# A change to a kernel

A Trainium2 kernel in raw Bass. Each change is traced through the code before it is run; then its result is given, and at the end why.

## The inputs

The reference program's inputs, by name, type and shape:

~~~text
L0_attn_x: float32 [16, 256, 128]
L0_attn_W_kv: float32 [128, 32]
L0_attn_g_kv: float32 [32]
L0_attn_W_kdec: float32 [32, 128]
L0_attn_W_vdec: float32 [32, 128]
L0_attn_W_q: float32 [128, 64]
L0_attn_W_qdec: float32 [64, 128]
L0_attn_W_krope: float32 [128, 512]
L0_attn_W_qrope: float32 [64, 512]
L0_attn_W_o: float32 [128, 128]
L0_ffn_router_w: float32 [128, 8]
L0_ffn_router_b: float32 [8]
L0_ffn_routed_w1: float32 [8, 128, 64]
L0_ffn_routed_w3: float32 [8, 128, 64]
L0_ffn_routed_w2: float32 [8, 64, 128]
L0_ffn_shared_w1: float32 [2, 128, 64]
L0_ffn_shared_w3: float32 [2, 128, 64]
L0_ffn_shared_w2: float32 [2, 64, 128]
L1_attn_Wq: float32 [128, 128]
L1_attn_Wk: float32 [128, 128]
L1_attn_Wv: float32 [128, 128]
L1_attn_Wo: float32 [128, 128]
L1_attn_rel_emb: float32 [32, 16]
L1_ffn_gate_w: float32 [8, 128]
L1_ffn_gate_b: float32 [8]
L1_ffn_w1: float32 [8, 512, 128]
L1_ffn_b1: float32 [8, 512]
L1_ffn_w2: float32 [8, 128, 512]
L1_ffn_b2: float32 [8, 128]
L2_attn_Wq: float32 [128, 256]
L2_attn_Wk: float32 [128, 256]
L2_attn_Wv: float32 [128, 256]
L2_attn_Wo: float32 [256, 128]
L2_ffn_gamma_light: float32 [128]
L2_ffn_wq_light: float32 [128, 512]
L2_ffn_wkv_light: float32 [128, 1024]
L2_ffn_wo_light: float32 [512, 128]
L2_ffn_q_routing_token: float32 [128]
L2_ffn_kv_routing_token: float32 [128]
L2_ffn_gamma_heavy: float32 [128]
L2_ffn_wq_heavy: float32 [128, 512]
L2_ffn_wkv_heavy: float32 [1024, 128]
L2_ffn_wo_heavy: float32 [512, 128]
L3_attn_Wqkv_w: float32 [3072, 128]
L3_attn_Wqkv_b: float32 [3072]
L3_attn_Wo_w: float32 [128, 1024]
L3_attn_Wo_b: float32 [128]
L3_attn_ghost: float32 [16]
L3_ffn_index_b: int32 [256]
L3_ffn_index_t: int32 [256]
L3_ffn_sw1: float32 [64, 128]
L3_ffn_sb1: float32 [64]
L3_ffn_sw2: float32 [64, 128]
L3_ffn_sb2: float32 [64]
L3_ffn_sw3: float32 [128, 64]
L3_ffn_sb3: float32 [128]
L3_ffn_s_ln_g: float32 [64]
L3_ffn_s_ln_b: float32 [64]
L3_ffn_sg_w: float32 [1, 128]
L3_ffn_sg_b: float32 [1]
L3_ffn_eg_w: float32 [8, 128]
L3_ffn_eg_b: float32 [8]
L3_ffn_exp_bias: float32 [8]
L3_ffn_ew1: float32 [8, 64, 128]
L3_ffn_eb1: float32 [8, 64]
L3_ffn_ew2: float32 [8, 64, 128]
L3_ffn_eb2: float32 [8, 64]
L3_ffn_ew3: float32 [8, 128, 64]
L3_ffn_eb3: float32 [8, 128]
L3_ffn_sel_ln_g: float32 [64]
L3_ffn_sel_ln_b: float32 [64]
~~~

## The kernel

This version passes the check below. Parts that the changes do not touch are left out, as marked.

~~~python
import math
from contextlib import ExitStack
import numpy as np
import concourse.bass as bass
from concourse import mybir
ALU = mybir.AluOpType
ACT = mybir.ActivationFunctionType
AX = mybir.AxisListType
F32 = mybir.dt.float32
U32 = mybir.dt.uint32
P = 128
BATCH, SEQ, DM = 16, 256, 128
TILES = BATCH * SEQ // P
# ... lines 14 to 16 left out
CREDIT = 1
BANK = 512
W_COLS = (5760, 8864)
def rope_tables(dim, heads_rows, content, scale, through=1.0):
# ... lines 21 to 26 left out
    two = np.concatenate([np.zeros((content, SEQ), np.float32), s], 0)
# ... lines 28 to 38 left out
def shape_constants():
# ... lines 40 to 51 left out
    logk = np.zeros((P, 1), np.float32)
    logk[0:BATCH] = np.log(np.float32(144.0))
    logk[BATCH:2 * BATCH] = np.log(np.float32(256.0))
    before = np.concatenate([(c < q), (c < q + P)], 1).astype(np.float32)
# ... lines 56 to 61 left out
        ("content40", np.tile(np.pad(np.tile(np.arange(40) < 8, 3), (0, P - 120)).astype(np.float32), (P, 1))),
# ... lines 63 to 78 left out
STAGED = {"rope40q": 0, "content40": 0, "rope40k": 0, "gaterows": 1, "rope8q": 2, "rope8k": 2, "bucket": 2, "future": 2, "before": 5}
class Core:
    def __init__(self, nc, ctx, dram):
# ... lines 82 to 88 stand in the diff
        self.W = [ctx.enter_context(nc.sbuf_tensor(f"W{i}", [P, W_COLS[i]], F32)) for i in range(2)]
        self.bank = [ctx.enter_context(nc.psum_tensor(f"bank{i}", [P, BANK], F32)) for i in range(8)]
# ... lines 91 to 93 left out
    def const(self, name, rows=P):
        if name in STAGED:
            return weight(self, STAGED[name], name)[0:rows, :]
        a, n = self.at[name]
        return self.cst[0:rows, a:a + n]
# ... lines 99 to 147 left out
def counter(start):
    total = [start]
# ... lines 150 to 157 left out
def normalize_stage(core, ctx, n, first=False, last=False, unit=False, next_weights=()):
    nc, X, XT = core.nc, core.X, core.XT
# ... lines 160 to 162 left out
    LOADS = 4 if first else 0
    BY_ACT = 5
    credited = []
    sem = lambda s: new_sem(core, ctx, f"n{n}_{s}", credited)
    with ExitStack() as mem:
# ... lines 168 to 170 left out
        normed = mem.enter_context(nc.sbuf_tensor(f"n{n}_unit", [P, TILES, DM], F32)) if unit else X
# ... lines 172 to 175 left out
        ident = core.const("ident")
        block = mem.enter_context(nc.Block())
        @block.sync
        def _(sp):
            give_credit(sp, credited)
            if first:
                sp.dma_start(core.cst[:, :], core.dram["consts"]).then_inc(core.consts_in, 16)
                x = core.dram["x"].rearrange("(t p) d -> p t d", p=P)
                for k in range(LOADS):
                    part = slice(k * TILES // LOADS, (k + 1) * TILES // LOADS)
# ... lines 186 to 260 left out
        self.hps = P // self.dvp
# ... lines 262 to 268 left out
def attention_stage(core, ctx, n, hd, steps, epilogue, setup=None, moments=True,
                    next_weights=(), head_bias=False, ghost=None, weights_of=None):
    nc, X, XT = core.nc, core.X, core.XT
    wk = n if weights_of is None else weights_of
    H, dv, dvp, hps, slots, keys, units = hd.H, hd.dv, hd.dvp, hd.hps, hd.slots, hd.keys, hd.units
    U = len(units)
    LT, LV = (3, 5) if U >= 8 else (2, 3)
    LE = LV - 1 if hd.two_banks else LV
# ... lines 277 to 279 left out
    credited = []
    sem = lambda s: new_sem(core, ctx, f"a{n}_{s}", credited)
    mem = ExitStack()
    sb = lambda s, shape, dt=F32: mem.enter_context(nc.sbuf_tensor(f"a{n}_{s}", shape, dt))
    with mem:
        mem.callback(retire, core, credited)
# ... lines 286 to 292 stand in the diff
        B["v"] = [sb(f"v{i}", [P, 2, H, dvp]) for i in range(2)]
        masked = hd.causal
        R = 4
        sm = [sb(f"sm{i}", [P, BANK]) for i in range(R)] if masked else None
# ... lines 297 to 301 left out
        rx = sb("rx", [P, H, dvp])
        rt = sb("rt", [P, slots, P])
        on = sb("on", [P, slots, P])
        B["bias"] = sb("bias", [P, H, SEQ]) if head_bias else None
        S = {}
        for s in ("x_copied", "step_mm", "step_out", "k_spread", "k_out", "scores", "masked", "probs", "turned", "turned_out0",
                  "turned_out1", "values", "recip", "repeated", "rep_turned", "rep_out", "normed", "projected",
                  "residual", "stats", "aggregated", "v_zero", "ghosted",
                  "rope_added", "epilogue", "moments_kept"):
            S[s] = sem(s)
        steps.alloc(sb, sem, B, S)
        B["stat"] = sb("stat", [P, 6])
        B["mv"] = sb("mv", [P, 2])
        epilogue.alloc(sb, B)
        if head_bias:
            bias_setup_stage(core, ctx, B["bias"][:, :, :])
        ident = core.const("ident")
        causal = core.const("causal")
        hmask = core.const(f"heads{hd.D}")
# ... lines 321 to 331 stand in the diff
            while h < h0 + nh:
                c = h // hd.hpc
# ... lines 334 to 351 left out
        def in_pair(i, s):
            return not (isinstance(i, int) and i == BATCH // 2)
        def ending(i, s, lag):
            return [e for e in range(-4, 4) if end_of(e) == s - lag and lagging(i, s, lag)]
# ... lines 356 to 361 left out
        def _(pe):
            pe.wait_ge(core.weights_in[wk], loaded_count(wk))
            def scores(i, s):
                b, u = divmod(s % (2 * U), U)
                qt, h0, nh = units[u]
                k0, kw = keys[qt]
                read = S["masked"] if masked else S["probs"]
# ... lines 369 to 375 stand in the diff
                    rows = hd.rows(c)
                    mm = pe.matmul(sbank[s % 2][:, (h - h0) * kw:(h - h0 + m) * kw],
# ... lines 378 to 380 left out
            def turn(i, s):
# ... lines 382 to 385 left out
                for j in range(4):
                    mm = pe.transpose(tbank[s % 2][:, j * P:(j + 1) * P], pr[s % R][:, j * P:(j + 1) * P], ident)
                mm.then_inc(S["turned"], 1)
            def values(i, s):
                b, u = divmod(s % (2 * U), U)
# ... lines 391 to 396 stand in the diff
                nb = kw // P
                for h in range(h0, h0 + nh):
                    slot, j = divmod(h, hps)
                    ob = obank[slot // 4] if hd.two_banks else obank[qt]
                    o = ob[j * dvp:(j + 1) * dvp, (slot % 4) * P:(slot % 4 + 1) * P]
                    for kb in range(nb):
                        col = ((h - h0) * nb + kb) * P
                        mm = pe.matmul(o, B["v"][b][:, k0 // P + kb, h, :], pt[s % R][:, col:col + P],
                                       start=(kb == 0), stop=(kb == nb - 1))
                mm.then_inc(S["values"], 1)
            def epi_turn(i, e):
                for r in range(EW):
                    ne = (4 * i + e) * EW + r
                    if r == 0:
                        pe.wait_ge(S["repeated"], 4 * i + e + 1 + CREDIT)
                        pe.wait_ge(S["residual"], 4 * i + e + CREDIT)
                    pe.wait_ge(S["rep_out"], ne + CREDIT)
                    for j in range(4):
                        mm = pe.transpose(EPI[:, j * P:(j + 1) * P],
                                          rx[:, (r * 4 + j) * hps:(r * 4 + j + 1) * hps, :].rearrange("p a b -> p (a b)"),
                                          ident)
                    mm.then_inc(S["rep_turned"], 1)
            def epi_project(i, e):
                pe.wait_ge(S["normed"], 4 * i + e + 1 + CREDIT)
                wo = epilogue.wo
                for j in range(slots):
                    mm = pe.matmul(EPI[:, 0:DM], on[:, j, :], wo[:, j * DM:(j + 1) * DM],
                                   start=(j == 0), stop=(j == slots - 1))
                mm.then_inc(S["projected"], 1)
            def step(i, b, j):
                seq = 2 * i + b
                pe.wait_ge(S["step_out"], seq * NS + j + CREDIT)
                if j == 0:
                    pe.wait_ge(S["x_copied"], seq + 1 + CREDIT)
                steps.pe(pe, core, B, S, PRE, j, b % 2, seq).then_inc(S["step_mm"], 1)
            for j in range(NS):
                step(0, 0, j)
# ... lines 434 to 442 stand in the diff
                    values(i, v)
                for e in ending(i, s, LE + 2):
# ... lines 445 to 450 stand in the diff
            dve.wait_ge(core.weights_in[wk], loaded_count(wk))
            for b in range(2):
                dve.memset(B["v"][b][:, :, :, :], 0.0).then_inc(S["v_zero"], 1)
            def mask(i, s):
# ... lines 455 to 458 left out
                if masked:
                    dve.wait_ge(S["probs"], total(i, 2 * U, s - R + 1) + CREDIT)
# ... lines 461 to 500 left out
            def residual(i, e):
# ... lines 502 to 519 left out
            def step(i, b, j):
                seq = 2 * i + b
                if steps.engine[j] == "dve":
                    dve.wait_ge(S["step_mm"], seq * NS + j + 1 + CREDIT)
                    if steps.kinds[j] == "v":
                        dve.wait_ge(S["v_zero"], 2 + CREDIT)
                        dve.wait_ge(S["values"], total(i, 2 * U, (b - 1) * U) + CREDIT)
                    if steps.kinds[j] == "k" and not steps.roped:
                        dve.wait_ge(S["k_spread"], seq * NK + CREDIT)
                    if steps.roped and steps.kinds[j] in "qk":
                        dve.wait_ge(S["rope_added"], seq * NR + max(steps.rank(j) - 1, 0) + CREDIT)
                    steps.dve(dve, core, B, S, PRE, j, b % 2, seq).then_inc(S["step_out"], 1)
            steps.before(dve, core, B, S)
            for j in range(NS):
                step(0, 0, j)
# ... lines 535 to 543 stand in the diff
                for e in ending(i, s, 1):
                    recip(i, e)
                if moments:
                    for e in ending(i, s, LE + 5):
# ... lines 548 to 550 left out
                    for e in ending(i, s, LE + 3):
                        tile_stats(i, e)
                for e in ending(i, s, LE + 2):
# ... lines 554 to 559 stand in the diff
            act.wait_ge(core.weights_in[wk], loaded_count(wk))
            def probs(i, s):
                b, u = divmod(s % (2 * U), U)
# ... lines 563 to 565 left out
                act.wait_ge(S["turned"], total(i, 2 * U, s - R + 1) + CREDIT)
                if u in (0, per_qt[0]):
                    e = s // U * 2 + qt
                    act.wait_ge(S["recip"], total(i, 4, e - 1) + CREDIT)
                src = sm[s % R] if masked else sbank[s % 2]
                for h in range(nh):
                    ins = act.activation(pr[s % R][:, h * kw:(h + 1) * kw], src[:, h * kw:(h + 1) * kw], ACT.Exp,
                                         bias=top[:, qt, h0 + h:h0 + h + 1], scale=-1.0,
                                         accum_out=den[:, qt, h0 + h:h0 + h + 1])
                ins.then_inc(S["probs"], 1)
            def turn_out(i, s):
                act.wait_ge(S["turned"], i * 2 * U + s + 1 + CREDIT)
                act.wait_ge(S["values"], total(i, 2 * U, s - R + 1) + CREDIT)
                act.activation(pt[s % R][:, :], tbank[s % 2][:, :], ACT.Copy).then_inc(S["turned_out1"], 1)
            def rep_out(i, e):
                for r in range(EW):
                    act.wait_ge(S["rep_turned"], (4 * i + e) * EW + r + 1 + CREDIT)
                    if r == 0:
                        act.wait_ge(S["normed"], 4 * i + e + CREDIT)
                    act.activation(rt[:, 4 * r:4 * r + 4, :].rearrange("p a b -> p (a b)"), EPI[:, :],
                                   ACT.Copy).then_inc(S["rep_out"], 1)
            def step(i, b, j):
                seq = 2 * i + b
                if steps.engine[j] == "act":
                    act.wait_ge(S["step_mm"], seq * NS + j + 1 + CREDIT)
                    if steps.kinds[j] == "k":
                        act.wait_ge(S["k_spread"], seq * NK + CREDIT)
                    steps.act(act, core, B, S, PRE, j, b % 2, seq).then_inc(S["step_out"], 1)
            for j in range(NS):
                step(0, 0, j)
# ... lines 596 to 618 stand in the diff
                if kind not in "qk":
                    return
                c0, c1 = steps.chunks_of[j]
                if steps.roped:
                    r = steps.rank(j)
                    rows = hd.rows(c0)
                    pool.wait_ge(S["step_out"], seq * NS + j + 1 + CREDIT)
                    dst = (B["q"][b % 2] if kind == "q" else B["k"])[0:rows, c0, :]
                    if kind == "k":
                        pool.wait_ge(S["k_spread"], seq * NK + CREDIT)
                    tt = B["tt"][j % 2]
                    pool.tensor_tensor(dst, tt[0:rows, 0, :], tt[0:rows, 1, :], ALU.add).then_inc(S["rope_added"], 1)
                if kind == "k":
                    if steps.roped:
                        pool.wait_ge(S["rope_added"], seq * NR + r + 1 + CREDIT)
                    else:
                        pool.wait_ge(S["step_out"], seq * NS + j + 1 + CREDIT)
                    for c in range(c0, c1):
                        a, z, rows = c * hd.hpc, min(H, (c + 1) * hd.hpc), hd.rows(c)
                        ins = pool.tensor_tensor(
                            B["kx"][b % 2][0:rows, a:z, :],
                            B["k"][0:rows, c:c + 1, :].to_broadcast([rows, z - a, SEQ]),
                            hmask[0:rows, 0:z - a].unsqueeze(2).to_broadcast([rows, z - a, SEQ]), ALU.mult)
                    ins.then_inc(S["k_spread"], 1)
            def repeat(i, e):
                pool.wait_ge(S["recip"], 4 * i + e + 1 + CREDIT)
                pool.wait_ge(S["rep_turned"], (4 * i + e) * EW + CREDIT)
# ... lines 646 to 652 stand in the diff
                for e in ending(i, s, 1):
# ... lines 654 to 663 stand in the diff
def joined(ap):
    return ap.rearrange("p t d -> p (t d)")
class Steps:
    roped = False
    def alloc(self, sb, sem, B, S):
        if self.roped:
# ... lines 670 to 676 stand in the diff
        return len(self.kinds)
    def rank(self, j):
        return sum(1 for k in self.kinds[:j] if k in "qk")
def value_out(dve, B, PRE, b, dv, H):
    return dve.tensor_copy(B["v"][b][:, :, :, 0:dv], PRE[:, 0:2 * H * dv].rearrange("p (t h d) -> p t h d", t=2, h=H))
class RotarySteps(Steps):
    roped = True
    def __init__(self, stage):
        self.kinds = ["q", "k", "v"]
        self.engine = ["dve"] * 3
        self.chunks_of = [(0, 1), (0, 1), None]
        self.stage = stage
    def pe(self, pe, core, B, S, PRE, j, b, seq):
# ... lines 690 to 699 stand in the diff
            table = core.const("rope8" + self.kinds[j])
            return dve.tensor_tensor(B["tt"][j % 2][:, :, :].rearrange("p a b -> p (a b)"), PRE[:, :], table, ALU.mult)
        return value_out(dve, B, PRE, b, 8, 16)
class Epilogue:
# ... lines 704 to 707 left out
    def dve(self, dve, core, B, S, i, e, xt, y):
        dve.tensor_tensor(xt, y, xt, ALU.add).then_inc(S["residual"], 1)
def bias_setup_stage(core, ctx, bias):
    nc = core.nc
    credited = []
    sem = lambda s: new_sem(core, ctx, f"bias_{s}", credited)
# ... lines 714 to 716 left out
    with ExitStack() as mem:
        mem.callback(retire, core, credited)
        rows = mem.enter_context(nc.sbuf_tensor("bias_rows_sb", [16, 383], F32))
# ... lines 720 to 750 left out
def l1_attention(core, ctx, next_weights=()):
# ... lines 752 to 754 left out
class PlainSteps(Steps):
    def __init__(self, stage, names, width, vwidth, dv, scale, biases=None, value_scale=None):
# ... lines 757 to 759 left out
        self.nv, self.dv, self.vwidth, self.value_scale = nv, dv, vwidth, value_scale
        self.kinds = ["q"] * n + ["k"] * n + ["v"] * nv
        self.engine = ["act"] * n + ["act"] * n + ["dve"] * nv
        self.chunks_of = [(2 * j, 2 * j + 2) for j in range(n)] * 2 + [None] * nv
    def alloc(self, sb, sem, B, S):
        if self.biases:
            B["nbq"] = sb("nbq", [P, 8])
            S["bias_scaled"] = sem("bias_scaled")
# ... lines 768 to 771 left out
    def pe(self, pe, core, B, S, PRE, j, b, seq):
        kind = self.kinds[j]
        w = weight(core, self.stage, self.names["qkv".index(kind)])
# ... lines 775 to 792 stand in the diff
        q = self.kinds[j] == "q"
        dst = B["q"][b] if q else B["k"]
        if not self.biases:
            return act.activation(dst[:, c0:c1, :].rearrange("p c t -> p (c t)"), PRE[:, :], ACT.Copy,
                                  scale=self.scale if q else 1.0)
        act.wait_ge(S["bias_scaled"], 1 + CREDIT)
        for c in range(c0, c1):
            bias = B["nbq"][:, c:c + 1] if q else weight(core, self.stage, self.biases[1])[:, c:c + 1]
            ins = act.activation(dst[:, c, :], PRE[:, (c - c0) * SEQ:(c - c0 + 1) * SEQ], ACT.Identity,
                                 bias=bias, scale=self.scale if q else 1.0)
        return ins
    def dve(self, dve, core, B, S, PRE, j, b, seq):
        H = self.vwidth // self.dv
# ... lines 806 to 809 left out
        t, part = divmod(r, per)
# ... lines 811 to 818 left out
def l2_attention(core, ctx, next_weights=()):
    hd = Heads(16, 16, 16, [(0, P), (0, SEQ)], causal=True)
    steps = PlainSteps(4, ("l2_wq", "l2_wk", "l2_wv"), 256, 256, 16, -1.0 / math.sqrt(8.0))
    attention_stage(core, ctx, 4, hd, steps, Epilogue(weight(core, 4, "l2_wo")), next_weights=next_weights)
class BiasedEpilogue(Epilogue):
# ... lines 824 to 827 left out
    def dve(self, dve, core, B, S, i, e, xt, y):
        dve.tensor_tensor(B["yb"][:, :], y, self.bo, ALU.add).then_inc(S["epilogue"], 1)
        dve.wait_ge(S["epilogue"], 4 * i + e + 1 + CREDIT)
        dve.tensor_tensor(xt, B["yb"][:, :], xt, ALU.add).then_inc(S["residual"], 1)
def l3_attention(core, ctx, next_weights=()):
    hd = Heads(16, 64, 64, [(0, P), (0, SEQ)], causal=True)
    steps = PlainSteps(6, ("l3_wq", "l3_wk", "l3_wv"), 1024, 1024, 64, -1.0 / 8.0, biases=("l3_bq", "l3_bk", "l3_bv"))
    attention_stage(core, ctx, 6, hd, steps, BiasedEpilogue(weight(core, 6, "l3_wo"), weight(core, 6, "l3_bo")),
                    next_weights=next_weights, ghost="l3_ghost")
class LatentSteps(Steps):
    roped = True
    def __init__(self, rkv, F):
        self.kinds = ["pre"] + ["q"] * 6 + ["k"] * 6 + ["v"]
        self.engine = ["dve"] * 14
        self.chunks_of = [None] + [(c, c + 1) for c in range(6)] * 2 + [None]
# ... lines 843 to 867 stand in the diff
        a, z = c * 120, min(640, (c + 1) * 120)
        m = z - a
# ... lines 870 to 877 stand in the diff
            return dve.tensor_tensor(B["table"][b][:, 0:SEQ], PRE[:, 0:SEQ], core.const("rope40k")[:, 0:SEQ], ALU.add)
        if kind == "v":
# ... lines 880 to 885 left out
        if kind == "k":
            dve.wait_ge(S["sines"], 2 + CREDIT)
            dve.wait_ge(S["step_out"], seq * self.count + 1 + CREDIT)
        table = B["table"][b][0:m, :] if kind == "k" else core.const("rope40q", m)
        return dve.tensor_tensor(B["tt"][j % 2][0:m, :, :].rearrange("p a b -> p (a b)"), PRE[0:m, :], table, ALU.mult)
def fold_stage(core, ctx, F):
    nc, bank = core.nc, core.bank
    credited = []
    sem = lambda s: new_sem(core, ctx, f"fold_{s}", credited)
# ... lines 895 to 925 left out
def latent_stage(core, ctx, KV, rkv):
    nc = core.nc
    credited = []
    sem = lambda s: new_sem(core, ctx, f"kv_{s}", credited)
    x_copied, kv_mm, kv_out, squared, mean_ready, std_ready, rkv_ready, pad_zero = (
        sem("x_copied"), sem("mm"), sem("out"), sem("squared"), sem("mean"), sem("std"), sem("rkv"), sem("pad_zero"))
    with ExitStack() as mem:
        mem.callback(retire, core, credited)
        xs = [mem.enter_context(nc.sbuf_tensor(f"kv_xs{i}", [P, SEQ], F32)) for i in range(2)]
# ... lines 935 to 937 left out
        @block.sync
        def _(sp):
# ... lines 940 to 947 stand in the diff
                    carry_waits(core, pool)
                    pool.tensor_copy(xs[b][:, :], core.XT[:, bass.ds((2 * i + b) * SEQ, SEQ)]).then_inc(x_copied, 1)
        @block.tensor
        def _(pe):
            pe.wait_ge(core.weights_in[0], loaded_count(0))
            with pe.Fori(0, BATCH // 2) as i:
                for b in range(2):
                    pe.wait_ge(x_copied, 2 * i + b + 1 + CREDIT)
# ... lines 956 to 961 left out
        def _(dve):
            with dve.Fori(0, BATCH // 2) as i:
                for b in range(2):
# ... lines 965 to 972 left out
                    dve.tensor_reduce(rkv[:, bass.ds(2 * s, 2)], sq[:, :, :], AX.X, ALU.add).then_inc(squared, 1)
            dve.wait_ge(squared, BATCH + CREDIT)
            dve.tensor_scalar(rkv[:, 0:TILES], rkv[:, 0:TILES], 1.0 / 32, 1e-6, ALU.mult, ALU.add).then_inc(mean_ready, 1)
            dve.wait_ge(std_ready, 1 + CREDIT)
            dve.reciprocal(rkv[:, 0:TILES], std[:, :]).then_inc(rkv_ready, 1)
        @block.scalar
        def _(act):
            act.wait_ge(mean_ready, BATCH + 1 + CREDIT)
# ... lines 981 to 988 stand in the diff
        latent_stage(core, ctx, KV, rkv)
        hd = Heads(16, 40, 8, [(0, P), (0, SEQ)], causal=True)
        attention_stage(core, ctx, 0, hd, LatentSteps(rkv, F), Epilogue(weight(core, 0, "l0_wo")),
                        next_weights=next_weights)
def over(ap, shape, axis):
    return ap.unsqueeze(axis).to_broadcast(shape)
def gate_stage(core, ctx, n, w, m, dve_part, act_part, outs, setup=None):
    nc = core.nc
    credited = []
    sem = lambda s: new_sem(core, ctx, f"g{n}_{s}", credited)
    logits_mm, logits_out, logits_turned, dve_done, act_done, ready, turned, turned_out, extra = [
        sem(s) for s in ("logits_mm", "logits_out", "logits_turned", "dve_done", "act_done", "ready", "turned",
                         "turned_out", "extra")]
    GR = TOK // BANK
    with ExitStack() as mem:
        mem.callback(retire, core, credited)
        LT = mem.enter_context(nc.sbuf_tensor(f"g{n}_LT", [m, TOK], F32))
        sb = lambda s, shape, dt=F32: mem.enter_context(nc.sbuf_tensor(f"g{n}_{s}", shape, dt))
        B = {"logits": core.bank[0][:, 0:TILES * m].rearrange("p (t e) -> p t e", e=m), "sb": sb}
        if setup:
            setup(B)
        ident = core.const("ident")
# ... lines 1011 to 1093 left out
        dve.tensor_tensor(B["two"][:, :, :], over(iota, SH, 1), over(B["idxf"][:, :, 1], SH, 2), ALU.is_equal).then_inc(dve_done, 1)
# ... lines 1095 to 1104 left out
        dve.tensor_tensor(B["two"][:, :, :], B["two"][:, :, :], over(B["p2"][:, :], SH, 2), ALU.mult).then_inc(dve_done, 1)
# ... lines 1106 to 1111 left out
def l0_ffn(core, ctx, next_weights=()):
    nc, X, XT = core.nc, core.X, core.XT
    credited = []
    sem = lambda s: new_sem(core, ctx, f"f0_{s}", credited)
    with ExitStack() as mem:
        mem.callback(retire, core, credited)
        sb = lambda s, shape, dt=F32: mem.enter_context(nc.sbuf_tensor(f"f0_{s}", shape, dt))
# ... lines 1119 to 1123 left out
        B = {"stat": sb("stat", [P, 6]), "mv": sb("mv", [P, 2])}
        up, silu_out, product, hidden, down, residual, stats, aggregated, kept = [
            sem(s) for s in ("up", "silu_out", "product", "hidden", "down", "residual", "stats", "aggregated", "kept")]
        w = lambda s: weight(core, 1, s)
        ident = core.const("ident")
# ... lines 1129 to 1238 left out
SORTED = 40
def l1_places(core, ctx, win, gate, R):
    nc, bank = core.nc, core.bank
    credited = []
    sem = lambda s: new_sem(core, ctx, f"p1_{s}", credited)
# ... lines 1244 to 1246 left out
        sb = lambda s, shape, dt=F32: mem.enter_context(nc.sbuf_tensor(f"p1_{s}", shape, dt))
        tot, before = sb("tot", SH), [sb(f"before{i}", SH) for i in range(2)]
        n, full, tiles, part, start, shift = (sb("n", [P, 8]), sb("full", [P, 8, TILES]), sb("tiles", [P, 8]),
                                              sb("part", [P, 8, 8]), sb("start", [P, 8]), sb("shift", [P, 8]))
# ... lines 1251 to 1311 left out
def l1_ffn(core, ctx, next_weights=()):
# ... lines 1313 to 1318 left out
    with ExitStack() as outer:
        osb = lambda s, shape, dt=F32: outer.enter_context(nc.sbuf_tensor(f"f1_{s}", shape, dt))
        win, gate = osb("win", SH), osb("gate", SH)
        R = {"expert": osb("expert", [P, SORTED], mybir.dt.int32), "place": osb("place", [P, TILES], U32),
             "gval": osb("gval", [P, TILES])}
        l1_gates(core, ctx, win, gate)
        l1_places(core, ctx, win, gate, R)
        credited = []
        sem = lambda s: new_sem(core, ctx, f"f1_{s}", credited)
# ... lines 1328 to 1489 left out
    credited = []
    sem = lambda s: new_sem(core, ctx, f"sel_{s}", credited)
# ... lines 1492 to 1494 left out
        sb = lambda s, shape, dt=F32: mem.enter_context(nc.sbuf_tensor(f"sel_{s}", shape, dt))
# ... lines 1496 to 1522 left out
def l3_ffn(core, ctx, next_weights=()):
    nc, X, XT = core.nc, core.X, core.XT
# ... lines 1525 to 1528 left out
    ident, bank = core.const("ident"), core.bank
    with ExitStack() as outer:
        osb = lambda s, shape, dt=F32: outer.enter_context(nc.sbuf_tensor(f"f3_{s}", shape, dt))
        M = {"jcol": osb("jcol", [P, SELT]), "jrow": osb("jrow", [P, NSEL])}
        U = osb("U", [P, NZ, HF])
# ... lines 1534 to 1536 left out
        credited = []
        sem = lambda s: new_sem(core, ctx, f"f3a_{s}", credited)
# ... lines 1539 to 1761 left out
        credited = []
        with ExitStack() as mem:
# ... lines 1764 to 1771 left out
            sem = lambda s: new_sem(core, ctx, f"f3b_{s}", credited)
# ... lines 1773 to 1829 left out
            def _(dve):
# ... lines 1831 to 1838 left out
                with dve.Fori(0, GR // 2) as i:
                    place_set(i, 0)
                    place_set(i, 1)
                    for g in range(2):
# ... lines 1843 to 1857 left out
                        dve.wait_ge(residual, G + 1 + CREDIT)
# ... lines 1859 to 1863 left out
def routing_stage(core, ctx, VS, SQ):
    nc, XT = core.nc, core.XT
    R = 2 * BATCH
    credited = []
    sem = lambda s: new_sem(core, ctx, f"r_{s}", credited)
    with ExitStack() as mem:
        mem.callback(retire, core, credited)
        sb = lambda s, shape, dt=F32: mem.enter_context(nc.sbuf_tensor(f"r_{s}", shape, dt))
        s, t, junk, sc, u, sel = [sb(n, [R, SEQ]) for n in ("s", "t", "junk", "sc", "u", "sel")]
        smax, na, m, S, L = [sb(n, [R, 1]) for n in ("smax", "na", "m", "S", "L")]
        ones = sb("ones", [R, P])
        row = [sb(f"row{i}", [R, SEQ]) for i in range(2)]
        own, prod, tie, ahead = sb("own", [P, 2]), sb("prod", [P, P]), sb("tie", [P, 2, SEQ]), sb("ahead", [P, 2, SEQ])
        rank, chosen = sb("rank", [P, TILES]), sb("chosen", [P, TILES])
        (products, s_ready, low_ready, shifted, summed, logged, na_ready, scored, exped, selected, turned, turned_out,
         spread, row_ready, owned, tied, counted, ranked, picked, scaled) = [sem(n) for n in (
             "products", "s_ready", "low_ready", "shifted", "summed", "logged", "na_ready", "scored", "exped", "selected",
             "turned", "turned_out", "spread", "row_ready", "owned", "tied", "counted", "ranked", "picked", "scaled")]
        logk, before, ident = core.const("logk", R), core.const("before"), core.const("ident")
# ... lines 1883 to 1908 left out
        def _(pool):
            pool.wait_ge(exped, 1 + CREDIT)
            with pool.Fori(0, BATCH // 2) as i:
                for b in range(2):
                    pool.wait_ge(spread, 2 * i + CREDIT)
                    pool.tensor_tensor(row[b][:, :], sc[:, :],
                                       ident[0:R, bass.ds(2 * i + b, 1)].to_broadcast([R, SEQ]),
                                       ALU.mult).then_inc(row_ready, 1)
        @block.scalar
        def _(act):
            nc.scalar.preload_act_table_set("natural_log_exp_and_others")
            def log_sum(n):
                act.wait_ge(shifted, n + 1 + CREDIT)
                act.activation(junk[:, :], t[:, :], ACT.Exp, accum_out=S[:, :]).then_inc(summed, 1)
                act.wait_ge(summed, n + 1 + CREDIT)
                act.activation(L[:, :], S[:, :], ACT.Ln).then_inc(logged, 1)
            log_sum(0)
            with act.Fori(1, DESCENTS) as n:
                log_sum(n)
            act.wait_ge(scored, 1 + CREDIT)
            act.activation(sc[:, :], t[:, :], ACT.Exp).then_inc(exped, 1)
        @block.vector
        def _(dve):
            dve.wait_ge(core.weights_in[5], loaded_count(5))
            for k, names in (("l2_gl", ("l2_wql", "l2_wkl", "l2_wvl")), ("l2_gh", ("l2_wqh", "l2_wkh", "l2_wvh"))):
                for n in names:
                    w = weight(core, 5, n)
                    dve.tensor_scalar(w, w, weight(core, 5, k), None, ALU.mult)
            dve.memset(ones[:, :], 1.0)
            dve.memset(VS[:, BATCH, :], 0.0)
            dve.memset(t[:, :], 0.0).then_inc(shifted, 1)
            dve.wait_ge(products, 1 + CREDIT)
            dve.tensor_copy(s[:, :], bank[0][0:R, 0:SEQ]).then_inc(s_ready, 1)
            dve.wait_ge(s_ready, 1 + CREDIT)
            dve.tensor_reduce(smax[:, :], s[:, :], AX.X, ALU.max).then_inc(s_ready, 1)
            dve.memset(m[:, :], 0.0).then_inc(low_ready, 1)
            dve.wait_ge(low_ready, 1 + CREDIT)
            dve.wait_ge(logged, 1 + CREDIT)
            dve.tensor_scalar(na[:, :], L[:, :], m[:, :], logk, ALU.add, ALU.subtract).then_inc(na_ready, 1)
            dve.wait_ge(s_ready, 2 + CREDIT)
            with dve.Fori(1, DESCENTS) as n:
                dve.wait_ge(na_ready, n + CREDIT)
                dve.tensor_tensor(m[:, :], smax[:, :], na[:, :], ALU.min).then_inc(low_ready, 1)
                dve.wait_ge(low_ready, n + 1 + CREDIT)
                dve.tensor_scalar(t[:, :], s[:, :], na[:, :], m[:, :], ALU.min, ALU.subtract).then_inc(shifted, 1)
                dve.wait_ge(logged, n + 1 + CREDIT)
                dve.tensor_scalar(na[:, :], L[:, :], m[:, :], logk, ALU.add, ALU.subtract).then_inc(na_ready, 1)
            dve.wait_ge(na_ready, DESCENTS + CREDIT)
            dve.tensor_scalar(t[:, :], s[:, :], na[:, :], 0.0, ALU.subtract, ALU.min).then_inc(scored, 1)
            dve.wait_ge(exped, 1 + CREDIT)
            dve.tensor_scalar(u[:, :], sc[:, :], -1.0, 1.0, ALU.mult, ALU.add).then_inc(selected, 1)
            dve.wait_ge(selected, 1 + CREDIT)
# ... lines 1961 to 1963 left out
            dve.tensor_copy(SQ[:, :].rearrange("p (b h) -> p b h", h=2), by_row[:, 0:BATCH, :]).then_inc(turned_out, 1)
            dve.tensor_copy(VS[:, 0:BATCH, :], by_row[:, BATCH:R, :]).then_inc(turned_out, 1)
# ... lines 1966 to 2003 left out
def l2_ffn(core, ctx, next_weights=()):
# ... lines 2005 to 2018 left out
        core = Core(nc, ctx, dram)
        normalize_stage(core, ctx, 0, first=True, next_weights=(0, 1))
        l0_attention(core, ctx)
        normalize_stage(core, ctx, 1, next_weights=(2,))
        l0_ffn(core, ctx)
        normalize_stage(core, ctx, 2, next_weights=(3,))
        l1_attention(core, ctx)
        normalize_stage(core, ctx, 3, next_weights=(4,))
        l1_ffn(core, ctx)
        normalize_stage(core, ctx, 4, next_weights=(5,))
        l2_attention(core, ctx)
        normalize_stage(core, ctx, 5, next_weights=(6,))
        l2_ffn(core, ctx)
        normalize_stage(core, ctx, 6, next_weights=(7,))
# ... lines 2033 to 2035 left out
        normalize_stage(core, ctx, 8, last=True)
# ... lines 2037 to 2045 left out
def lay_out(v):
# ... lines 2047 to 2081 left out
    for s, kind in (("l", "light"), ("h", "heavy")):
# ... lines 2083 to 2095 left out
    w, bias = v["L3_attn_Wqkv_w"].T, v["L3_attn_Wqkv_b"]
# ... lines 2097 to 2115 left out
    for k in "bt":
        index = v[f"L3_ffn_index_{k}"]
# ... lines 2118 to 2140 left out
~~~

## The check

Each version is built for the chip and then run in the instruction-level simulator with its race detector on. The run must end, and the outputs must be finite and agree with the reference within bounds. A version can fail by a data race, a semaphore race, a deadlock, NaN or inf, wrong values, a read of memory that it has not written, or a refusal by the build. The simulator fills memory that was never written with NaN and refuses most reads of bytes that still belong to an earlier tile.

## Change 1, to the kernel above

~~~diff
--- before.py
+++ after.py
@@ -82,7 +82,7 @@
         self.nc, self.dram = nc, dram
         self.at, table, _ = shape_constants()
         self.X = ctx.enter_context(nc.sbuf_tensor("X", [P, TILES, DM], F32))
-        self.XT = ctx.enter_context(nc.sbuf_tensor("XT", [P, (BATCH + 1) * SEQ], F32))
+        self.XT = ctx.enter_context(nc.sbuf_tensor("XT", [P, (BATCH + 2) * SEQ], F32))
         self.cst = ctx.enter_context(nc.sbuf_tensor("cst", [P, table.shape[1]], F32))
         self.mv = ctx.enter_context(nc.sbuf_tensor("mv", [P, TILES, 2], F32))
         self.rstd = ctx.enter_context(nc.sbuf_tensor("rstd", [P, TILES], F32))
@@ -286,7 +286,7 @@
         S0, S1, T0, T1, O0, O1, PRE, EPI = core.bank
         sbank, tbank, obank = [S0, S1], [T0, T1], [O0, O1]
         B = {}
-        B["xs"] = sb("xs", [P, SEQ])
+        B["xs"] = [sb(f"xs{i}", [P, SEQ]) for i in range(2)]
         B["q"] = [sb(f"q{i}", [P, hd.chunks, SEQ]) for i in range(2)]
         B["k"] = sb("k", [P, hd.chunks, SEQ])
         B["kx"] = [sb(f"kx{i}", [P, H, SEQ]) for i in range(2)]
@@ -321,11 +321,12 @@
         NS = steps.count
         NK = steps.kinds.count("k")
         NR = NK + steps.kinds.count("q")
+        NB = steps.kinds.index("v")
         EW = 2 if hd.two_banks else 1
         block = mem.enter_context(nc.Block())
         at_slot = [[] for _ in range(U)]
         for j in range(NS):
-            at_slot[min(U - 1, 1 + j * (U - 1) // NS)].append(j)
+            at_slot[j * U // NS].append(j)
         def unit_runs(u):
             qt, h0, nh = units[u]
             h = h0
@@ -369,7 +370,7 @@
                 pe.wait_ge(read, total(i, 2 * U, s - 1) + CREDIT)
                 if u == 0:
                     pe.wait_ge(S["k_spread"], (2 * i + b + 1) * NK + CREDIT)
-                    pe.wait_ge(S["step_out"], (2 * i + b + 1) * NS + CREDIT)
+                    pe.wait_ge(S["step_out"], (2 * i + b) * NS + NB + CREDIT)
                     if steps.roped:
                         pe.wait_ge(S["rope_added"], (2 * i + b + 1) * NR + CREDIT)
                 for h, m, c in unit_runs(u):
@@ -391,6 +392,8 @@
                 qt, h0, nh = units[u]
                 k0, kw = keys[qt]
                 pe.wait_ge(S["turned_out%d" % (s % 2)], i * U + s // 2 + 1 + CREDIT)
+                if u == 0:
+                    pe.wait_ge(S["step_out"], total(i, 2 * NS, (s // U + 1) * NS) + CREDIT)
                 if h0 == 0:
                     e = s // U * 2 + qt
                     pe.wait_ge(S["normed"], total(i, 4, e - (0 if hd.two_banks else 1)) + CREDIT)
@@ -434,9 +437,6 @@
             def slot(i, s):
                 if in_pair(i, s):
                     scores(i, s)
-                    b, u = divmod(s, U)
-                    for j in at_slot[u]:
-                        step(i, b + 1, j)
                 for v in lagging(i, s, LT):
                     turn(i, v)
                 for v in lagging(i, s, LV):
@@ -445,6 +445,9 @@
                     epi_project(i, e)
                 for e in ending(i, s, LE):
                     epi_turn(i, e)
+                if in_pair(i, s):
+                    for j in at_slot[s % U]:
+                        step(i, s // U + 1, j)
             slots_of_pair(pe, slot)
         @block.vector
         def _(dve):
@@ -535,9 +538,6 @@
             def slot(i, s):
                 if in_pair(i, s):
                     mask(i, s)
-                    b, u = divmod(s, U)
-                    for j in at_slot[u]:
-                        step(i, b + 1, j)
                 for v in lagging(i, s, LT):
                     if v % 2 == 0:
                         turn_out(i, v)
@@ -554,6 +554,9 @@
                     residual(i, e)
                 for e in ending(i, s, LE + 1):
                     norm(i, e)
+                if in_pair(i, s):
+                    for j in at_slot[s % U]:
+                        step(i, s // U + 1, j)
             slots_of_pair(dve, slot)
         @block.scalar
         def _(act):
@@ -596,23 +599,23 @@
             def slot(i, s):
                 if in_pair(i, s):
                     probs(i, s)
-                    b, u = divmod(s, U)
-                    for j in at_slot[u]:
-                        step(i, b + 1, j)
                 for v in lagging(i, s, LT):
                     if v % 2 == 1:
                         turn_out(i, v)
                 for e in ending(i, s, LE):
                     rep_out(i, e)
+                if in_pair(i, s):
+                    for j in at_slot[s % U]:
+                        step(i, s // U + 1, j)
             slots_of_pair(act, slot)
         @block.gpsimd
         def _(pool):
             def copy_x(i, b):
                 seq = 2 * i + b
-                pool.wait_ge(S["step_mm"], seq * NS + CREDIT)
+                pool.wait_ge(S["step_mm"], total(i, 2 * NS, (b - 1) * NS) + CREDIT)
                 carry_waits(core, pool)
-                steps.copy_x(pool, core, B, S, seq)
-                pool.tensor_copy(B["xs"][:, :], XT[:, bass.ds(seq * SEQ, SEQ)]).then_inc(S["x_copied"], 1)
+                steps.copy_x(pool, core, B, S, b % 2, seq)
+                pool.tensor_copy(B["xs"][b % 2][:, :], XT[:, bass.ds(seq * SEQ, SEQ)]).then_inc(S["x_copied"], 1)
             def step(i, b, j):
                 seq = 2 * i + b
                 kind = steps.kinds[j]
@@ -646,7 +649,9 @@
                 carry_waits(core, pool)
                 pool.tensor_copy(rx[:, :, :], rden[:, e % 2, :].unsqueeze(2).to_broadcast([P, H, dvp])
                                  ).then_inc(S["repeated"], 1)
+            pool.wait_ge(credited[-1], CREDIT)
             copy_x(0, 0)
+            copy_x(0, 1)
             for j in range(NS):
                 step(0, 0, j)
             def slot(i, s):
@@ -654,10 +659,10 @@
                     repeat(i, e)
                 if in_pair(i, s):
                     b, u = divmod(s, U)
-                    if u == 0:
-                        copy_x(i, b + 1)
                     for j in at_slot[u]:
                         step(i, b + 1, j)
+                    if u == U // 2:
+                        copy_x(i, b + 2)
             slots_of_pair(pool, slot)
 def total(i, each, k):
     return max(i * each + k, 0) if isinstance(i, int) else i * each + k
@@ -670,7 +675,7 @@
             B["tt"] = [sb(f"tt{i}", [P, 2, SEQ]) for i in range(2)]
     def before(self, dve, core, B, S):
         pass
-    def copy_x(self, pool, core, B, S, seq):
+    def copy_x(self, pool, core, B, S, b, seq):
         pass
     @property
     def count(self):
@@ -690,10 +695,10 @@
         w = lambda s: weight(core, self.stage, s)
         if self.kinds[j] in "qk":
             k = self.kinds[j]
-            pe.matmul(PRE[:, 0:SEQ], w(f"l1_w{k}"), B["xs"][:, :], start=True, stop=True)
-            return pe.matmul(PRE[:, SEQ:2 * SEQ], w(f"l1_w{k}rot"), B["xs"][:, :], start=True, stop=True)
+            pe.matmul(PRE[:, 0:SEQ], w(f"l1_w{k}"), B["xs"][b][:, :], start=True, stop=True)
+            return pe.matmul(PRE[:, SEQ:2 * SEQ], w(f"l1_w{k}rot"), B["xs"][b][:, :], start=True, stop=True)
         for t in range(2):
-            mm = pe.matmul(PRE[:, t * P:(t + 1) * P], B["xs"][:, t * P:(t + 1) * P], w("l1_wv"), start=True, stop=True)
+            mm = pe.matmul(PRE[:, t * P:(t + 1) * P], B["xs"][b][:, t * P:(t + 1) * P], w("l1_wv"), start=True, stop=True)
         return mm
     def dve(self, dve, core, B, S, PRE, j, b, seq):
         if self.kinds[j] in "qk":
@@ -775,18 +780,18 @@
         if kind in "qk":
             c0, c1 = self.chunks_of[j]
             for c in (c0, c0 + 1):
-                mm = pe.matmul(PRE[:, (c - c0) * SEQ:(c - c0 + 1) * SEQ], w[:, c * P:(c + 1) * P], B["xs"][:, :],
+                mm = pe.matmul(PRE[:, (c - c0) * SEQ:(c - c0 + 1) * SEQ], w[:, c * P:(c + 1) * P], B["xs"][b][:, :],
                                start=True, stop=True)
             return mm
         r = j - self.kinds.index("v")
         if self.nv == 1:
             for t in range(2):
-                mm = pe.matmul(PRE[:, t * self.vwidth:(t + 1) * self.vwidth], B["xs"][:, t * P:(t + 1) * P],
+                mm = pe.matmul(PRE[:, t * self.vwidth:(t + 1) * self.vwidth], B["xs"][b][:, t * P:(t + 1) * P],
                                w, start=True, stop=True)
             return mm
         per = self.nv // 2
         t, part = divmod(r, per)
-        return pe.matmul(PRE[:, :], B["xs"][:, t * P:(t + 1) * P], w[:, part * BANK:(part + 1) * BANK],
+        return pe.matmul(PRE[:, :], B["xs"][b][:, t * P:(t + 1) * P], w[:, part * BANK:(part + 1) * BANK],
                          start=True, stop=True)
     def act(self, act, core, B, S, PRE, j, b, seq):
         c0, c1 = self.chunks_of[j]
@@ -843,25 +848,25 @@
         self.rkv, self.F = rkv, F
     def alloc(self, sb, sem, B, S):
         Steps.alloc(self, sb, sem, B, S)
-        B["rms_diagonal"] = sb("rms_diagonal", [P, 2, P])
+        B["rms_diagonal"] = [sb(f"rms_diagonal{i}", [P, 2, P]) for i in range(2)]
         B["table"] = [sb(f"table{i}", [P, 2 * SEQ]) for i in range(2)]
         S["diagonal"] = sem("diagonal")
         S["sines"] = sem("sines")
     def before(self, dve, core, B, S):
         for b in range(2):
             dve.tensor_copy(B["table"][b][:, SEQ:], core.const("rope40k")[:, SEQ:]).then_inc(S["sines"], 1)
-    def copy_x(self, pool, core, B, S, seq):
+    def copy_x(self, pool, core, B, S, b, seq):
         two = [P, 2, P]
-        pool.tensor_tensor(B["rms_diagonal"][:, :, :], over(core.const("ident"), two, 1),
+        pool.tensor_tensor(B["rms_diagonal"][b][:, :, :], over(core.const("ident"), two, 1),
                            over(self.rkv[:, bass.ds(seq * 2, 2)], two, 2), ALU.mult).then_inc(S["diagonal"], 1)
     def pe(self, pe, core, B, S, PRE, j, b, seq):
         kind = self.kinds[j]
         if kind == "pre":
             pe.wait_ge(S["diagonal"], seq + 1 + CREDIT)
-            return pe.matmul(PRE[:, 0:SEQ], core.const("content40"), B["rms_diagonal"][:, :, :], start=True, stop=True)
+            return pe.matmul(PRE[:, 0:SEQ], core.const("content40"), B["rms_diagonal"][b][:, :, :], start=True, stop=True)
         if kind == "v":
             for t in range(2):
-                mm = pe.matmul(PRE[:, t * P:(t + 1) * P], B["xs"][:, t * P:(t + 1) * P], self.F["v"][:, :],
+                mm = pe.matmul(PRE[:, t * P:(t + 1) * P], B["xs"][b][:, t * P:(t + 1) * P], self.F["v"][:, :],
                                start=True, stop=True)
             return mm
         c = self.chunks_of[j][0]
@@ -870,8 +875,8 @@
         if m <= 64:
             carry_waits(core, pe)
         rot = self.F["qrot"][:, a:z] if kind == "q" else weight(core, 0, "l0_wkrot")[:, a:z]
-        pe.matmul(PRE[0:m, 0:SEQ], self.F[kind][:, a:z], B["xs"][:, :], start=True, stop=True)
-        return pe.matmul(PRE[0:m, SEQ:2 * SEQ], rot, B["xs"][:, :], start=True, stop=True)
+        pe.matmul(PRE[0:m, 0:SEQ], self.F[kind][:, a:z], B["xs"][b][:, :], start=True, stop=True)
+        return pe.matmul(PRE[0:m, SEQ:2 * SEQ], rot, B["xs"][b][:, :], start=True, stop=True)
     def dve(self, dve, core, B, S, PRE, j, b, seq):
         kind = self.kinds[j]
         if kind == "pre":
@@ -940,8 +945,8 @@
             give_credit(sp, credited)
         @block.gpsimd
         def _(pool):
-            pool.memset(KV[:, TILES:TILES + 2, :], 0.0).then_inc(pad_zero, 1)
-            pool.memset(rkv[:, TILES:TILES + 2], 0.0).then_inc(pad_zero, 1)
+            pool.memset(KV[:, TILES:, :], 0.0).then_inc(pad_zero, 1)
+            pool.memset(rkv[:, TILES:], 0.0).then_inc(pad_zero, 1)
             with pool.Fori(0, BATCH // 2) as i:
                 for b in range(2):
                     pool.wait_ge(kv_mm, 2 * i + CREDIT)
@@ -981,8 +986,8 @@
             act.activation(std[:, :], rkv[:, 0:TILES], ACT.Sqrt).then_inc(std_ready, 1)
 def l0_attention(core, ctx, next_weights=()):
     with ExitStack() as mem:
-        KV = mem.enter_context(core.nc.sbuf_tensor("KV", [P, TILES + 2, 32], F32))
-        rkv = mem.enter_context(core.nc.sbuf_tensor("rkv", [P, TILES + 2], F32))
+        KV = mem.enter_context(core.nc.sbuf_tensor("KV", [P, TILES + 4, 32], F32))
+        rkv = mem.enter_context(core.nc.sbuf_tensor("rkv", [P, TILES + 4], F32))
         F = {s: mem.enter_context(core.nc.sbuf_tensor(f"folded_{s}", [P, n], F32))
              for s, n in (("q", 640), ("qrot", 640), ("k", 640), ("v", P))}
         fold_stage(core, ctx, F)
~~~

### Trace

1. Hunks in order.
- XT grows from (BATCH+1)*SEQ to (BATCH+2)*SEQ columns, 1 KiB more per partition.
- `B["xs"]` becomes two buffers.
- `NB = steps.kinds.index("v")` is new, and `at_slot` changes from `min(U-1, 1+j*(U-1)//NS)` to `j*U//NS`.
- PE `scores` waits `step_out` for `NB` steps of the sequence instead of NS. `values` gains a `step_out` wait at u == 0.
- On PE, DVE and ACT, steps move to the end of the slot.
- Pool: `copy_x` gets a new `step_mm` wait, parity buffers, a prologue wait on `credited[-1]`, two prologue copies, and `copy_x(i, b+2)` at u == U//2.
- `copy_x` signatures gain b; the `pe` functions read `B["xs"][b]`; `rms_diagonal` is doubled.
- KV and rkv get TILES+4 columns, and the pad memsets cover them.

2. Indices of `copy_x`. In the loop i runs to 7 (pairs of BATCH=16) and b is 0 or 1, so b+2 gives seq 2i+2 and 2i+3, at most 17. XT columns 17*256 to 18*256 = (BATCH+2)*SEQ, so the access is in bounds. rkv columns 34 and 35 lie inside TILES+4 = 36. Who writes XT columns 16*256 to 18*256? Formerly column block 16 was read as a pad, so some code wrote it or cleared it. The writer is not in the diff. Lines 91 to 93, inside Core's constructor, and lines 186 to 260, which hold the rest of normalize_stage, are left out. A memset written as `XT[:, BATCH * SEQ:]` would cover the new block; one written with a fixed end would not. This stays open for now.

3. Does anything read the value of seq 17? `copy_x` for seq 17 copies XT block 17 into xs[1]. Steps run for seq 2i+b+1, at most 16, and those of seq 16 use xs[0]. So xs[1] holding seq 17 is never used by a matmul, but the Pool copy itself reads XT block 17, and the check refuses a read of unwritten memory. KV and rkv were widened together with their memsets `KV[:, TILES:, :]` and `rkv[:, TILES:]`, while no XT write appears in the diff. The old block 16 had to be written for the old version to pass, in left-out lines. Whether that write ends at the end of XT is decided there.

4. Parity. Prologue: copy_x(0,0) goes to xs[0], copy_x(0,1) to xs[1]. Steps of seq 0 read b%2 = 0. In the loop `step(i, s//U+1, j)`: b=0 gives seq 2i+1 on xs[1], b=1 gives seq 2i+2 on xs[0] through b%2 = 0. `steps.pe(..., b % 2, seq)` passes the parity already. copy_x(i,2) goes to xs[0] with seq 2i+2; copy_x(i,3) to xs[1] with seq 2i+3. These match.

5. WAR of xs. copy_x(i,2) waits `step_mm >= i*2NS + NS + CREDIT`, the end of seq 2i, the last reader of xs[0]. copy_x(i,3) waits 2NS, the end of seq 2i+1. The prologue clamps: total(0, ., -NS) = 0 and 0. Are the counts exact? step_mm counts all PE steps in sequence order, so this is sufficient. `x_copied` for seq needs seq+1: the prologue gives 2 and each copy one more. Both wait and increment are Pool/PE ordered, and the waits pass.

6. Liveness. Pool in slot (i, b, u) issues steps for seq 2i+b+1, then the copy at u == U//2. That copy waits for the PE to finish seq 2i+b, whose matmuls were issued during the previous half. The PE does not need copy seq 2i+b+2 before the next half, so no cycle arises. The ghost slots in `slots_of_pair` are left out; `in_pair` keeps only i != BATCH//2.

7. Pool's own step waits. `k_spread` for a k step needs step_out of j. DVE k steps (roped) wait `rope_added >= seq*NR + rank-1`, which Pool produces for earlier steps in order. Pool runs `repeat` first in its slot, waiting on `recip` from DVE, emitted by `ending(i,s,1)` before the DVE steps of that slot. `repeat` also waits `rep_turned` of earlier e. PE `epi_turn` for ending lag LE runs before the steps in the PE slot. For slot s, Pool repeat of e with end s-1 needs rep_turned of e-1, ended at least some slots earlier. Latest unit ends: e and e-1 are per_qt apart. With U=4 and units 2 per qt, e-1 ended at s-3; epi_turn for it is at slot s-3+LE. With LE=3 that is slot s on PE. PE slot s before epi_turn runs scores, turn, values, epi_project, none depending on Pool's steps of slot s. The scores at u=0 wait k_spread for steps of earlier slots only. That clears.

8. scores at u=0: `step_out >= seq*NS + NB` plus k_spread and rope_added. For plain steps, q and k are on ACT and v on DVE. step_out is shared by two engines, but PE matmuls are serialized by `step_out >= seq*NS+j`, so the order is by PRE. q and k indices precede v in all kinds lists: RotarySteps NB=2, Latent 13, Plain 2n. The coverage is right.

9. Is the v step always complete for values at u=0? s=0: total = i*2NS + NS; s=U: 2NS. seq b of pair i is (2i+b+1)*NS, the same. For negative s from the lagging previous pair, u==0 with s = -U: s//U+1 = 0, giving i*2NS for seq 2i-1, total 2i*NS. Right. Could the wait overshoot? The last v step is issued at slot index (NS-1)*U//NS, at most U-1, before the next half's start; values lag LV more. No cycle.

10. WAR on v, q, kx and k, now with steps starting at slot 0. DVE's v step waits `values >= total(i, 2U, (b-1)U)`, where b is the step's b. Step b=1 in slots 0..U-1 writes v[1], last used by seq 2i-1, whose values end at 2U*i: (b-1)U = 0, right. PE values for the last unit of seq 2i-1 are issued at slot U-1 of the preceding half plus LV. The v step is on slot (NS-1)*U//NS. Take U=4, LV=3: values(-1) occur at slot 2. The light stage's PlainSteps, NS=6, puts the first v at slot 4*4//6 = 2, after values in the same slot, because the steps moved to the end; RotarySteps, NS=3 and U=12, puts v at slot 8. For Latent, NS=14, H=16, dv 8; v at 13*U//14 = U-1. With U≥8 LV=5, so values(-1) at slot 4, v at slot 11 in Latent, where U=12. Plain with nv=1, n=1 has v at 2U//3 = 8 for U=12, past 4. For l3, n=4, nv=4: v begins at 8*U//12, 2U/3. For U=12 that is 8; the first matmul of v itself is not blocked, only DVE.

11. q and k writes. q[b%2] for step b=1 at slot 0 writes q[1], last read by scores of seq 2i-1. What orders it? The PE issues all scores of seq 2i-1 before the step matmul of seq 2i+1, in program order, and the engine that takes the step (ACT in the plain stages; DVE in the roped ones, with Pool's write behind it through step_out) waits on step_mm for that matmul. The Trainium skill says MATMULs start and complete in program order, so the increment covers the earlier scores. For step j=0 at slot 0 the scores(0) of seq 2i come first. kx[b%2] by Pool follows step_out, hence step_mm. B["k"] WAR is guarded by `k_spread >= seq*NK`. The same chain holds.

12. rope `tt[j%2]` WAR: rope_added rank-1. q of j=0 writes tt[0] after waiting seq*NR + max(rank-1,0): seq*NR at rank 0 covers everything prior. Unchanged. Latent `table[b]`, written by `pre` on DVE with b=seq parity: its last readers are DVE k steps of seq-2, complete because their step_out increments gate the PE, which the `pre` step_mm follows. That is ordered.

13. rms_diagonal WAR: copy for seq waits step_mm through seq-2, which includes its `pre`. `pool.tensor_tensor` runs before xs under the same wait. Read gate: `diagonal >= seq+1`. Fine.

14. The prologue wait: `pool.wait_ge(credited[-1], CREDIT)`. total clamps to 0 for both prologue copies, so copy_x already waits step_mm ≥ CREDIT. credited[-1] is the last semaphore made by `sem`, after steps.alloc, such as `sines`; with head_bias, bias_setup_stage has its own list. `give_credit` gives each credit from sp presumably in order, so this wait is met.

15. Space. Growth is 1 KiB (XT) + 1 KiB (xs) + 1 KiB (rms_diagonal) + 264 bytes of KV and rkv in stage 0. For l3: q and k with 8 chunks are 8 KiB each; q pair 16, k 8, kx 2*16 KiB = 32, v 2*2*16*64*4 = 16 KiB, X and W (16+35 KiB), XT 18. The total cannot be formed wholly.

16. Back to step 2. `KV[:, TILES:, :]` is now open-ended in the diff, in contrast to the previous `TILES:TILES + 2`. For XT's pad, the only candidate places are the left-out lines of Core or normalize_stage. The widening is consistent across three tensors, and the author of the KV change looked for pads; an XT pad memset written open-ended needs no diff.

17. Weighing. Orders over xs, q, kx, v and rms_diagonal close on `step_mm`, `values` and PE program order. The riskiest new access is Pool's copy of XT block 17 at i=7, b=1, u=U//2: bounds are closed by `(BATCH + 2) * SEQ`, but its first write lies in left-out lines. The second risk is space. The forecast is a pass; if it fails, an unwritten read comes first.

Verdict before the run: it passes the check (chance of passing: 72 in 100).

### Result

The version failed with a semaphore race.

~~~text
SemaphoreRace: Pool (I-3205) waits for semaphore $137 a0_sines >= 1, which can be met by DVE (I-1671) (incremented it to 1) and also by SP (I-430) (incremented it to 3): on hardware the wait may pass after either.
~~~

## Trying a fix

The message says that Pool's wait for `a0_sines` >= 1 can be met by DVE's increment to 1 as well as by the credit from SP, which here came as increment number 3. The wait is the new prologue line `pool.wait_ge(credited[-1], CREDIT)`. In stage 0 the last semaphore made is `S["sines"]`, and `before` on DVE adds 2 to it without waiting for Pool or for the credit. So the wait does not show that the credits are in, and the two prologue copies may run ahead of them. Step 14 named `sines` but overlooked DVE. In stage 6 `bias_scaled` is last and likely has the same slip. The repair can supply a last credited semaphore that nothing but SP raises; one made after `steps.alloc` serves every stage and also covers `x_copied` and `diagonal`.

~~~diff
--- before.py
+++ after.py
@@ -311,4 +311,5 @@
             S[s] = sem(s)
         steps.alloc(sb, sem, B, S)
+        S["all_credited"] = sem("all_credited")
         B["stat"] = sb("stat", [P, 6])
         B["mv"] = sb("mv", [P, 2])
@@ -650,5 +651,5 @@
                 pool.tensor_copy(rx[:, :, :], rden[:, e % 2, :].unsqueeze(2).to_broadcast([P, H, dvp])
                                  ).then_inc(S["repeated"], 1)
-            pool.wait_ge(credited[-1], CREDIT)
+            pool.wait_ge(S["all_credited"], CREDIT)
             copy_x(0, 0)
             copy_x(0, 1)
~~~

Only SP raises `all_credited`, so the wait has one source, and as the last one made it is likely credited after all the others. The two copies then start after the credits of `x_copied`, `diagonal` and `step_mm`. It costs one semaphore a stage; credit-only ones such as `epilogue` in stage 0 already exist, so retiring it is likely harmless. The main risk left is a hidden second fault: the copy of `XT` block 17, whose first write is not printed, or space. Chance of passing: 66 in 100.

The patched version passed the check.

The run confirms the repair; the patched version was not run on a chip. The patch cures the fault and keeps the early copies, at the price of one semaphore a stage. Without it the two prologue copies could not run ahead of every credit, as the text before the run may suggest: `copy_x` waits for that of `step_mm` in any case. The claims about SP's order of credits, the end of stage 6's list and `epilogue` being credit-only in stage 0 rest partly on left-out lines, and a pass does not prove them. The pass also bears out the copy of `XT` block 17 and the space.

## Why change 1 failed

The rule comes from the message: a wait for the first count identifies its source only if no other increment can supply that count first. An increment that the wait did not count is harmless when it is ordered after the wait or after the increments counted; the two in `before` were ordered after neither.

Before the change there was no such wait. The prologue made a single copy, and the next one waited for `step_mm` at `NS + CREDIT`.

On a chip the wait can also pass early. Whether that harms data is unclear, for `copy_x` still waits on `step_mm`.

The trace in hindsight. Step 14 asked only whether the wait would be met, not by whom. DVE's `k` steps wait for `2 + CREDIT` on `sines`, which shows three increments on it. Listing every incrementer of `credited[-1]` for `LatentSteps` would have exposed the race. That `copy_x` already waits for a credit on `step_mm` does not remove the ambiguity.

Step 15 miscounts the fixed buffers. Together the two W buffers take (5760 + 8864) * 4 = 58,496 bytes, about 57 KiB, beside 16 KiB for X; "16+35" leaves out the first W buffer.

Steps 2, 3 and 16 dwelt on Pool's copy of XT block 17, and step 17 ranked it as the main risk. The patch leaves that copy as it was, and the patched version passed a check that refuses a read of unwritten memory. The likely open-ended write of step 16 fits this, though its line is not printed.

To carry over. When a change adds a wait on a semaphore chosen by position, such as `credited[-1]`, resolve the name for each stage and list every engine that increments it. A threshold that another engine's increments can reach before the credit does not prove that the credit has arrived; increments ordered after the wait, or after the credit, do no harm.
